# A change to a kernel

A Trainium2 kernel in raw Bass. Each change is traced through the code before it is run; then its result is given, and at the end why.

## The inputs

From the reference program:

~~~python
kernel_name = 'mk_xattn_seq_d2_seqx_r4_a7b5fe'
~~~

The reference program's inputs, by name, type and shape:

~~~text
x: float32 [16, 128, 512]
ctx_2048: float32 [16, 128, 512]
mask_1x1xSxS2_fc1: float32 [1, 1, 128, 128]
mask_Bx1xSxS2_ff1: float32 [16, 1, 128, 128]
mask_BxS2_bf1: bool [16, 128]
L0_xattn_ln1_s: float32 [512]
L0_xattn_ln1_b: float32 [512]
L0_xattn_w_qkv: float32 [512, 1536]
L0_xattn_b_qkv: float32 [1536]
L0_xattn_w_ao: float32 [512, 512]
L0_xattn_b_ao: float32 [512]
L0_xattn_ln2_s: float32 [512]
L0_xattn_ln2_b: float32 [512]
L0_xattn_w_q: float32 [512, 512]
L0_xattn_b_q: float32 [512]
L0_xattn_w_kv: float32 [512, 1024]
L0_xattn_b_kv: float32 [1024]
L0_xattn_w_co: float32 [512, 512]
L0_xattn_b_co: float32 [512]
L0_xattn_ln3_s: float32 [512]
L0_xattn_ln3_b: float32 [512]
L0_xattn_w1: float32 [512, 2048]
L0_xattn_b1: float32 [2048]
L0_xattn_w2: float32 [2048, 512]
L0_xattn_b2: float32 [512]
L1_xattn_Wq: float32 [512, 512]
L1_xattn_Wk: float32 [512, 512]
L1_xattn_Wv: float32 [512, 512]
L1_xattn_Wo: float32 [512, 512]
L1_xattn_ln_gamma: float32 [512]
L1_xattn_ln_beta: float32 [512]
L1_xattn_gate: float32 [1]
~~~

## The kernel

This version passes the check below. Parts that the changes do not touch are left out, as marked.

~~~python
from contextlib import ExitStack
import concourse.bass as bass
from concourse import mybir
NB, T, H = 16, 128, 512
NH, HD = 16, 32
KC = H // 128
GB = 2
GT = GB * T
NG = NB // GB
FF = 4 * H
NPAIR = FF // 256
SLOTS = 8
STG = 4
EPS = 1e-5
SCALE = float(HD) ** -0.5
GELU_A, GELU_C = 0.044715, 0.7978845608028654
UNITS = {"A": dict(q=0, k=1, v=2, o=3), "B": dict(q=4, k=5, v=6, o=7), "D": dict(k=16, v=17, q=18, o=19)}
W1_UNIT = [8, 10, 12, 14]
W2_UNIT = [9, 11, 13, 15]
COL = dict(ln1_s=0, ln1_b=4, ln2_s=8, ln2_b=12, ln3_s=16, ln3_b=20, lna_s=24, lna_b=28,
           A_q=32, A_k=36, B_q=40, B_k=44, b1=48)
NCOL = 48 + FF // 128
ROW = dict(A_v=0, A_o=1, B_v=2, B_o=3, C_o=4)
ROW_SLOT = dict(A_v=0, A_o=1, B_v=0, B_o=2, C_o=1)
class Mark:
    def __init__(self, counter, value):
        self.counter, self.value = counter, value
class Counter:
    def __init__(self, sem, strides):
        self.sem, self.n, self.strides = sem, 0, strides
class Marks:
    def __init__(self, nc, ctx):
        self.nc, self.ctx = nc, ctx
        self.counters, self.made = [], []
        self.loop = None
        self.waited = {}
    def counter(self, name, attention=0, hidden=0):
        c = Counter(self.ctx.enter_context(self.nc.semaphore(name)), dict(attention=attention, hidden=hidden))
        c.name = name
        self.counters.append(c)
        return c
    def now(self, *counters):
        return [Mark(c, c.n) for c in counters]
    def up(self, instruction, counter, by=1):
        instruction.then_inc(counter.sem, by)
        counter.n += by
        mark = Mark(counter, counter.n)
        if self.loop:
            self.made.append(mark)
        return mark
    def wait(self, engine, *marks):
        for mark in marks:
            if mark is None:
                continue
            c = mark.counter
            key = (engine.engine, c.name)
            if self.waited.get(key, 0) >= mark.value:
                continue
            self.waited[key] = mark.value
            value = mark.value
            if self.loop and c.strides[self.loop[1]]:
                self.moving.add(c.name)
                assert mark.value > 0, c.name
                value = self.loop[0] * c.strides[self.loop[1]] + value
            engine.wait_ge(c.sem, value)
    def run(self, kind, turns, body):
        before = {c.name: c.n for c in self.counters}
        with self.nc.Fori(0, turns) as i:
            self.loop, self.waited, self.made, self.moving = (i, kind), {}, [], set()
            body(i)
        for c in self.counters:
            grown = c.n - before[c.name]
            assert grown == c.strides[kind] or (grown == 0 and c.name not in self.moving), (c.name, kind, grown)
            c.n += grown * (turns - 1)
            for mark in self.made:
                if mark.counter is c:
                    mark.value += grown * (turns - 1)
        self.loop, self.waited, self.made = None, {}, []
def build(nc, x, enc, mask_a, mask_b, mask_d, weights, columns, rows, gate, ident_in, out):
    f32, f32r, u8 = mybir.dt.float32, mybir.dt.float32r, mybir.dt.uint8
    ALU, ACT, AX = mybir.AluOpType, mybir.ActivationFunctionType, mybir.AxisListType
    pe, dve, act, pool, sp = nc.tensor, nc.vector, nc.scalar, nc.gpsimd, nc.sync
    ctx = ExitStack()
    with ctx:
        def sb(name, shape, dt=f32):
            return ctx.enter_context(nc.sbuf_tensor(name, shape, dt))
        whi = sb("weights_hi", [128, SLOTS, KC, H], f32r)
        wlo = sb("weights_lo", [128, SLOTS, KC, H], f32r)
        raw = sb("weights_raw", [128, STG, H])
# ... lines 90 to 93 left out
        qT = sb("qT", [128, 2, KC, GT])
        kT = sb("kT", [128, 2, KC, GT])
        vv = sb("v", [128, 2, GB, H])
        prob = sb("prob", [128, 2, NH * T])
        probT = sb("probT", [128, 2, 512])
        lnx = sb("ln_tile", [128, 2, H])
        res = sb("residual", [128, 2, H])
        msk = sb("mask", [128, 2, T])
        mbias = sb("mask_bias", [128, 2, T])
        mrow = sb("mask_rows", [128, 2, T], u8)
        cols = sb("columns", [128, NCOL])
        brow = sb("bias_rows", [128, 3, H])
        ident = sb("identity", [128, 128])
# ... lines 107 to 113 left out
        gatec = sb("gate", [128, 2])
        ps = ctx.enter_context(nc.psum_tensor("psum", [128, 8, 512], f32))
        S_BANK = 0
        T_BANK = 4
        U_BANK = 6
        xs = [x] + [nc.dram_tensor(f"stream{n}", (NB * T, H), f32, kind="Internal").ap() for n in (1, 2, 3)] + [out]
        m = Marks(nc, ctx)
        up, wait = m.up, m.wait
        c_const = m.counter("constants_loaded")
        c_power = m.counter("minus_half_set")
        c_small = m.counter("constants_made")
        c_raw = [m.counter(f"raw{k}_loaded", attention=16) for k in range(STG)]
        c_whi = m.counter("w_hi", attention=4)
        c_wlo = m.counter("w_lo", attention=4)
        c_wld = m.counter("w_lo_by_dve")
        c_lnx = [m.counter(f"ln_tile{t}_loaded", attention=32, hidden=32) for t in range(2)]
        c_rawx = [m.counter(f"raw_tile{t}_loaded", attention=32) for t in range(2)]
# ... lines 131 to 164 left out
        c_x = m.counter("stream_updated", attention=4, hidden=4)
# ... lines 166 to 174 left out
        for c, by in [(c, 1) for c in (c_pv, c_o, c_tr, c_scores, c_exp, c_rt, c_x, c_clo, c_pta, c_ptd)] + [(c, 16) for c in c_store]:
            sp.sem_inc(c.sem, by)
            c.n += by
        bank_free = [[] for _ in range(8)]
        at = {}
        def get(key):
            return at.get(key)
        for dst, src in ((ident[:, :], ident_in), (cols[:, :], columns), (gatec[:, 0:1], gate.to_broadcast([128, 1])),
                         (msk[:, 0, :], mask_a)):
            const = up(sp.dma_start(dst, src), c_const, 16)
        def load_bias_row(name):
            return up(sp.dma_start(brow[:, ROW_SLOT[name], :], rows[ROW[name]:ROW[name] + 1, :].to_broadcast([128, H])), c_const, 16)
        pool.memset(power[:, :], -0.5).then_inc(c_power.sem, 1)
        pool.wait_ge(c_power.sem, 1)
        for name in ("A_v", "A_o", "B_o"):
            const = load_bias_row(name)
        def fixed(engine):
            if m.loop:
                engine.nop(nofuse=True)
        def load_tile(t, src, row, counter):
            wait(sp, get(("lnx free", t)))
            at["lnx", t] = up(sp.dma_start(lnx[:, t, :], src[bass.ds(row, T), :]), counter[t], 16)
        def load_weight(unit, chunk, buf):
            wait(sp, get(("raw free", buf)))
            at["raw", buf] = up(sp.dma_start(raw[:, buf, :], weights[unit, chunk, :, :]) if isinstance(unit, int)
                                else sp.dma_start(raw[:, buf, :], weights[bass.ds(unit, 1), chunk, :, :].rearrange("a p n -> (a p) n")),
                                c_raw[buf], 16)
        def split_weight(slot, chunk, buf, by=pool, counter=None):
            if isinstance(slot, int):
                dst_hi, dst_lo = whi[:, slot, chunk, :], wlo[:, slot, chunk, :]
            else:
                dst_hi, dst_lo = (w[:, bass.ds(slot, 1), chunk, :].rearrange("p a n -> p (a n)") for w in (whi, wlo))
            free = None if m.loop else get(("slot free", slot))
            wait(act, at["raw", buf], free)
            hi = up(act.activation(dst_hi, raw[:, buf, :], ACT.Copy), c_whi)
            wait(by, hi, at["raw", buf])
            at["w"] = at["w", slot if isinstance(slot, int) else "loop"] = at["raw free", buf] = up(
                by.tensor_tensor(dst_lo, raw[:, buf, :], dst_hi.bitcast(f32), ALU.subtract), counter or c_wlo)
        def statistics():
            for t in range(GB):
                wait(dve, at["lnx", t], get("xhat"))
                a = up(dve.bn_stats(stats[:, t, :], lnx[:, t, :]), c_stat)
            for t in range(GB):
                wait(dve, a)
                fixed(dve)
                b = up(dve.bn_aggr(mv[:, t, :], stats[:, t, :]), c_stat)
            wait(pool, b)
            fixed(pool)
            c = up(pool.tensor_scalar(rstd[:, :], mv[:, :, 1], EPS, None, ALU.add), c_rstd)
            wait(pool, c)
            at["rstd"] = up(pool.tensor_tensor(rstd[:, :], rstd[:, :], power[:, :], ALU.pow), c_rstd)
        def normalise():
            for t in range(GB):
                wait(dve, at["rstd"])
                at["xhat"] = at["tile", t] = up(dve.tensor_scalar(
                    lnx[:, t, :], lnx[:, t, :], mv[:, t, 0:1], rstd[:, t:t + 1], ALU.subtract, ALU.mult), c_xhat)
        def fill_transpose(t, ln):
            wait(pe, at["tile", t] if ln else at["lnx", t], *bank_free[T_BANK + t])
            for c in range(KC):
                last = pe.transpose(ps[:, T_BANK + t, 128 * c:128 * c + 128], lnx[:, t, 128 * c:128 * c + 128], ident[:, :])
            at["ft", t] = up(last, c_ft if ln else c_fr)
        def fill_split(t, ln, buf, ln_name):
            hi, lo = (v[:, buf, :, T * t:T * t + T] for v in (xhi, xlo))
            src = ps[:, T_BANK + t, :].rearrange("p (c n) -> p c n", c=KC)
            free = at.get(("inputs free", buf))
            if ln:
                y = lnx[:, t, :].rearrange("p (c n) -> p c n", c=KC)
                g0, b0 = COL[ln_name + "_s"], COL[ln_name + "_b"]
                wait(act, at["ft", t])
                for c in range(KC):
                    last = act.activation(y[:, c, :], src[:, c, :], ACT.Identity, bias=cols[:, b0 + c:b0 + c + 1],
                                          scale=cols[:, g0 + c:g0 + c + 1])
                done = up(last, c_y)
                bank_free[T_BANK + t] = [done]
                wait(dve, done, free)
                a = up(dve.tensor_copy(hi, y), c_fhi)
                wait(pool, a, free)
                b = up(pool.tensor_tensor(lo, y, hi.bitcast(f32), ALU.subtract), c_flo)
                at["lnx free", t] = b
            else:
                at["lnx free", t] = at["ft", t]
                wait(act, at["ft", t], free)
                a = up(act.activation(hi, src, ACT.Copy), c_rhi)
                wait(dve, a, free)
                b = up(dve.tensor_tensor(lo, src, hi.bitcast(f32), ALU.subtract), c_rlo)
                bank_free[T_BANK + t] = [b]
            at["inputs", buf, t] = b
            at["inputs hi", buf, t] = a
        def project(phase, name, half, g_par, buf, bank, parts=(0, 1)):
            slot = UNITS[phase][name] % SLOTS
            if 0 in parts:
                wait(pe, *[at["inputs", buf, t] for t in (range(GB) if name != "v" else [half])], *bank_free[bank])
            for part in parts:
                if name == "v":
                    tok = slice(T * half, T * half + T)
                    todo = [(c, ps[:, bank, :], a[:, buf, c, tok], w[:, slot, c, :], 3 * c + n)
                            for c in range(2 * part, 2 * part + 2) for n, (a, w) in enumerate(((xhi, whi), (xhi, wlo), (xlo, whi)))]
                else:
                    o = slice(128 * (2 * half + part), 128 * (2 * half + part) + 128)
                    todo = [(c, ps[:, bank, GT * part:GT * part + GT], w[:, slot, c, o], a[:, buf, c, :], 3 * c + n)
                            for c in range(KC) for n, (w, a) in enumerate(((whi, xhi), (whi, xlo), (wlo, xhi)))]
                for c, dst, stationary, moving, n in todo:
                    last = pe.matmul(dst, stationary, moving, start=n == 0, stop=n == 3 * KC - 1)
            if 1 not in parts:
                return
            done = up(last, c_u)
            at["inputs free", buf] = at["slot free", slot] = done
            if name == "v":
                old = get(("v free", g_par))
                if phase == "D":
                    wait(act, done, old)
                    e = up(act.activation(vv[:, g_par, half, :], ps[:, bank, :], ACT.Copy), c_uv)
                else:
                    wait(dve, done, old)
                    e = up(dve.tensor_tensor(vv[:, g_par, half, :], ps[:, bank, :], brow[:, ROW_SLOT[phase + "_v"], :], ALU.add), c_ud)
            else:
                dst = (qT if name == "q" else kT)[:, g_par, 2 * half:2 * half + 2, :]
                wait(act, done, get(("qk free", g_par)))
                if phase == "D":
                    e = up(act.activation(dst, ps[:, bank, :].rearrange("p (c n) -> p c n", c=2), ACT.Copy), c_ua)
                else:
                    col = COL[f"{phase}_{name}"] + 2 * half
                    for k in range(2):
                        last = act.activation(dst[:, k, :], ps[:, bank, GT * k:GT * k + GT], ACT.Identity,
                                              bias=cols[:, col + k:col + k + 1])
                    e = up(last, c_ua)
            at[name, g_par] = e
            bank_free[bank] = [e]
        def unit_list(phase):
            if phase == "A":
                return [("q", 0, None), ("q", 1, None), ("k", 0, None), ("k", 1, None), ("v", 0, None), ("v", 1, None)]
            return [("k", 0, 0), ("k", 1, 0), ("v", 0, 0), ("v", 1, 0), ("q", 0, 1), ("q", 1, 1)]
        def mask_bias(phase, b, par):
            if phase == "B":
                wait(dve, at["mask", par], get(("mask bias free", par)))
                at["mask bias", par] = up(dve.tensor_scalar(mbias[:, par, :], msk[:, par, :], 1.0, 10000.0, ALU.subtract, ALU.mult), c_mb)
            if phase == "D":
                row = mrow[:, par, :]
                wait(dve, at["mask", par], get(("mask bias free", par)))
                a = at["mask free", par] = up(dve.tensor_scalar(mbias[:, par, :], row, 1.0, 3e38, ALU.subtract, ALU.mult), c_mb)
                wait(dve, a)
                at["mask bias", par] = up(dve.tensor_scalar(mbias[:, par, :], mbias[:, par, :], 4.0, None, ALU.mult), c_mb2)
        def period(phase, b, k, prev, cur=True, units=None, fills=(), weight=None, extra=()):
            par, gp, half = k % 2, (k // 2) % 2, k % 2
            pp = 1 - par
            pgp, phalf = ((k - 1) // 2) % 2, (k - 1) % 2
            P, Pp = prob[:, par, :], prob[:, pp, :]
            heads = lambda v: v.rearrange("p (h n) -> p h n", n=T)
            if prev:
                pph, pb = prev
                wait(sp, get(("stored", pp)))
                at["res", pp] = up(sp.dma_start(res[:, pp, :], xs["ABCD".index(pph)][bass.ds(pb * T, T), :]), c_res[pp], 16)
            for t in range(GB if fills else 0):
                src, row, ln_name, buf = fills
                load_tile(t, src, row + t * T, c_lnx if ln_name else c_rawx)
            if weight:
                load_weight(weight[0], weight[2], k % STG)
            if cur:
                wait(pe, at["q", gp], at["k", gp], at["v", gp], *(f for j in range(4) for f in bank_free[j]))
                for c in range(KC):
                    for j in range(4):
                        r, tk = slice(32 * j, 32 * j + 32), slice(T * half, T * half + T)
                        last = pe.matmul(ps[:, S_BANK + j, T * c:T * c + T], qT[r, gp, c, tk], kT[r, gp, c, tk], start=True, stop=True)
                scores = up(last, c_scores)
# ... lines 339 to 342 left out
                for h in range(2):
                    s = slice(1024 * h, 1024 * h + 1024)
                    wait(dve, scores, at["mask bias", par if phase != "A" else 0], get(("prob free", par)), const)
                    other = (msk[:, par if phase == "B" else 0, :] if phase != "D" else mbias[:, par, :])
                    at["masked", h] = up(dve.scalar_tensor_tensor(
# ... lines 348 to 354 left out
                if phase != "D":
                    for h in range(2):
                        s = slice(1024 * h, 1024 * h + 1024)
                        wait(pool, at["masked", h], at["mask bias", par if phase == "B" else 0])
                        mb = mbias[:, par if phase == "B" else 0, :]
                        at["masked", h] = up(pool.tensor_tensor(heads(P[:, s]), heads(P[:, s]),
# ... lines 361 to 364 left out
            def row_max(h):
                wait(dve, at["masked", h], get(("max free", par)))
                at["max", h] = up(dve.tensor_reduce(negmax[:, par, 8 * h:8 * h + 8], heads(P[:, 1024 * h:1024 * h + 1024]),
                                                    AX.X, ALU.max, negate=True), c_max)
            def exps(q):
                wait(act, at["max", q // 2], at["masked", q // 2], get(("total free", par)))
                for s in range(4 * q, 4 * q + 4):
                    last = act.activation(P[:, T * s:T * s + T], P[:, T * s:T * s + T], ACT.Exp,
                                          bias=negmax[:, par, s:s + 1], accum_out=total[:, par, s:s + 1])
                at["exp"] = up(last, c_exp)
            def unit(n, bank, parts=(0, 1)):
                if units:
                    uph, lst, ugp = units
                    name, hf, buf = lst[n]
                    project(uph, name, hf, ugp, ugp if buf is None else buf, bank, parts)
            def transpose_prob(c):
                bank = T_BANK + c % 2
                wait(pe, at["prob", pp], *bank_free[bank])
                for j in range(4):
                    last = pe.transpose(ps[:, bank, T * j:T * j + T], Pp[:, T * (4 * j + c):T * (4 * j + c) + T], ident[:, :])
# ... lines 385 to 387 left out
                if c % 2 == 0:
                    wait(act, done, get(("probT free", 0)))
                    e = up(act.activation(probT[:, 0, :], ps[:, bank, :], ACT.Copy), c_pta)
                else:
                    wait(dve, done, get(("probT free", 1)))
                    e = up(dve.tensor_copy(probT[:, 1, :], ps[:, bank, :]), c_ptd)
                bank_free[bank] = [e]
                at["probT", c % 2] = e
            def times_v(c):
                wait(pe, at["probT", c % 2], *(bank_free[0] if c == 0 else []))
                for j in range(4):
                    o = (4 * c + j) * HD
                    last = pe.matmul(ps[32 * j:32 * j + 32, 0, T * c:T * c + T], vv[:, pgp, phalf, o:o + HD],
                                     probT[:, c % 2, T * j:T * j + T], start=True, stop=True)
                at["pv"] = at["probT free", c % 2] = up(last, c_pv)
                if c == KC - 1 and phalf == 1:
                    at["v free", pgp] = at["pv"]
            def context_split():
                wait(act, at["pv"], get("ctx free"))
                a = up(act.activation(chi[:, 0, :], ps[:, 0, :], ACT.Copy), c_chi)
                wait(dve, a, get("ctx free"))
                at["ctx"] = up(dve.tensor_tensor(clo[:, 0, :], ps[:, 0, :], chi[:, 0, :].bitcast(f32), ALU.subtract), c_clo)
                bank_free[0] = [at["ctx"]]
# ... lines 411 to 414 left out
            if prev:
                transpose_prob(0)
                transpose_prob(1)
            if cur:
                row_max(0)
                exps(0)
            unit(1, U_BANK + 1)
            if cur:
                row_max(1)
            if prev:
                times_v(0)
                times_v(1)
                transpose_prob(2)
                transpose_prob(3)
            if normal:
                normalise()
            if cur:
                exps(1)
            unit(2, U_BANK, parts=(0,))
            if prev:
                times_v(2)
                times_v(3)
                context_split()
            unit(2, U_BANK, parts=(1,))
            if cur:
                exps(2)
            for t in range(GB if fills else 0):
                fill_transpose(t, normal)
                fill_split(t, normal, fills[3], fills[2])
            if cur:
                exps(3)
            if prev:
                slot = UNITS[pph]["o"] % SLOTS
                if pph != "D":
                    wait(pool, at["res", pp], const)
                    resb = up(pool.tensor_tensor(res[:, pp, :], res[:, pp, :], brow[:, ROW_SLOT[pph + "_o"], :], ALU.add), c_resb)
                wait(pe, at["ctx"], *bank_free[U_BANK + 1])
                n = 0
                for c in range(KC):
# ... lines 454 to 458 left out
                if pph != "D":
                    wait(dve, done, resb)
                    e = up(dve.tensor_tensor(res[:, pp, :], ps[:, U_BANK + 1, :], res[:, pp, :], ALU.add), c_x)
                else:
                    wait(dve, done, at["res", pp])
                    e = up(dve.scalar_tensor_tensor(res[:, pp, :], ps[:, U_BANK + 1, :], gatec[:, 1:2], res[:, pp, :],
                                                    ALU.mult, ALU.add), c_x)
                bank_free[U_BANK + 1] = [e]
                wait(sp, e)
                at["stored", pp] = up(sp.dma_start(xs["ABCD".index(pph) + 1][bass.ds(pb * T, T), :], res[:, pp, :]), c_store[pp], 16)
            if cur:
# ... lines 470 to 474 left out
                for h in range(2):
                    s = slice(1024 * h, 1024 * h + 1024)
                    rb = rtotal[:, par, 8 * h:8 * h + 8].unsqueeze(2).to_broadcast([128, 8, T])
                    at["prob", par] = up(dve.tensor_tensor(heads(P[:, s]), heads(P[:, s]), rb, ALU.mult), c_prob)
            if weight:
                split_weight(weight[1], weight[2], k % STG)
            for f in extra:
                f()
        def load_mask(phase, b, k):
            p, row = (k + 1) % 2, bass.ds((b + 1) * T, T)
            wait(sp, get(("mask free", p)))
            if phase == "B":
                ins = sp.dma_start(msk[:, p, :], mask_b[row, :])
            else:
                ins = sp.dma_start(mrow[:, p, :], mask_d[:, row].to_broadcast([128, T]))
            at["mask", p] = up(ins, c_mload[p], 16)
        def weight_now(units, chunks=range(KC)):
            todo = [(u, c) for u in units for c in chunks]
            for n, (u, c) in enumerate(todo):
                load_weight(u, c, n % STG)
                split_weight(u % SLOTS, c, n % STG)
        def attention(phase, first_prev, last_units, kv, q, next_kv, weights_from, weights_after, last_fills):
            lst = unit_list(phase)
            def step(b, k, i=None):
                odd = k % 2
                gp_next = (k // 2 + 1) % 2
                fills = ()
                if odd:
                    buf = (k // 2) % 2 if phase == "A" else 0
                    fills = (kv[0], (b - 1 + 2 * GB) * T, kv[1], buf)
                elif phase != "A":
                    fills = (q[0], (b + GB) * T, q[1], 1)
                weight = None
                if weights_from is not None:
                    u = b // 4 if i is None else i + (k == 0)
                    weight = (u + weights_from, u + weights_from % SLOTS, k)
                return dict(units=(phase, lst[3 * odd:3 * odd + 3], gp_next), fills=fills, weight=weight)
            if first_prev is None:
                pv, o, tr, sc, ex, rt = m.now(c_pv, c_o, c_tr, c_scores, c_exp, c_rt)
                at.update({("probT free", 0): pv, ("probT free", 1): pv, "ctx free": o, ("prob free", 1): tr,
                           ("v free", 1): pv, ("qk free", 1): sc, ("max free", 1): ex, ("total free", 1): rt})
                at["stored", 0], at["stored", 1] = m.now(*c_store)
                finished = {U_BANK + 1: m.now(c_x), 0: m.now(c_clo), T_BANK: m.now(c_pta), T_BANK + 1: m.now(c_ptd)}
            if phase == "B":
                at["mask free", 1], at["mask bias free", 1] = m.now(c_masked, c_biased)
            if phase == "D":
                at["mask bias free", 1], = m.now(c_masked)
                at["mask free", 1], = m.now(c_mb)
                load_mask("D", -1, 3)
            period(phase, 0, 0, first_prev, **step(0, 0))
            if first_prev is None:
                for bank, marks in finished.items():
                    bank_free[bank] = bank_free[bank] + marks
            if weights_from is not None:
                for slot in range(weights_from % SLOTS, weights_from % SLOTS + 4):
                    wait(act, get(("slot free", slot)))
                    wait(pool, get(("slot free", slot)))
            def body(i):
                for k in (1, 2, 3, 4):
                    b = i * 4 + k
                    period(phase, b, k % 4, (phase, i * 4 + (k - 1)), **step(b, k % 4, i))
            m.run("attention", 3, body)
            kw = step(13, 1)
            kw["fills"] = next_kv
            period(phase, 13, 1, (phase, 12), **kw)
            if phase == "A":
                wait(sp, *m.now(c_ud))
                b_v = load_bias_row("B_v")
                wait(dve, b_v)
            for b in (14, 15):
                kw = step(b, b % 4)
                kw["units"], kw["fills"] = None, last_fills[b - 14]
                if last_units:
                    wait(pe, at["w"])
                    kw["units"] = (last_units, unit_list(last_units)[3 * (b - 14):3 * (b - 14) + 3], 0)
                if weights_after:
                    kw["extra"] = [lambda u=weights_after[b - 14]: weight_now([u])]
                period(phase, b, b % 4, (phase, b - 1), **kw)
            wait(pe, at["w"])
        hx = lambda n: prob[:, 0, 512 * (n % 4):512 * (n % 4) + 512]
        hw = lambda n: prob[:, 1, 512 * (n % 4):512 * (n % 4) + 512]
        def pair(g, gp, jp, cur=True, ahead=1, last=2):
            bank = U_BANK + jp % 2
            if cur:
                slot = W1_UNIT[jp // 2] % SLOTS
                wait(pe, at["inputs", gp, 0], at["inputs", gp, 1], *bank_free[bank], None if m.loop else get(("w", slot)))
                for e in range(2):
                    o = slice(128 * (2 * (jp % 2) + e), 128 * (2 * (jp % 2) + e) + 128)
                    n = 0
                    for c in range(KC):
                        for w, a in ((whi, xhi), (whi, xlo), (wlo, xhi)):
                            mm = pe.matmul(ps[:, bank, GT * e:GT * e + GT], w[:, slot, c, o], a[:, gp, c, :],
                                           start=n == 0, stop=n == 3 * KC - 1)
                            n += 1
                h = at["slot free", slot] = at["inputs free", gp] = up(mm, c_h)
            if ahead:
                q = (jp - 1) % 4
                wait(act, at["tanh in", q])
                th = up(act.activation(hw(q), hw(q), ACT.Tanh, scale=GELU_A * GELU_C), c_th)
            if cur:
                wait(act, h, get(("hx free", jp % 4)))
                for e in range(2):
                    col = COL["b1"] + 2 * jp + e
                    ins = act.activation(hx(jp)[:, GT * e:GT * e + GT], ps[:, bank, GT * e:GT * e + GT], ACT.Identity,
                                         bias=cols[:, col:col + 1])
                x_ = up(ins, c_hx)
                bank_free[bank] = [x_]
                wait(act, x_, get(("hw free", jp % 4)))
                sq = up(act.activation(hw(jp), hx(jp), ACT.Square), c_sq)
            if ahead:
                wait(dve, th, at["hx", q])
                y = up(dve.scalar_tensor_tensor(hw(q), hw(q), 1.0, hx(q), ALU.add, ALU.mult), c_gy)
                at["hx free", q] = y
                gb = (jp - 1) % 2
                wait(dve, y, get(("gelu free", gb)))
                ghi = up(dve.tensor_scalar(chi[:, gb, :], hw(q), 0.5, None, ALU.mult), c_ghi)
            if cur:
                wait(dve, sq, x_)
                at["tanh in", jp % 4] = up(dve.scalar_tensor_tensor(hw(jp), hw(jp), 1.0 / GELU_A, hx(jp), ALU.add, ALU.mult), c_in)
                at["hx", jp % 4] = x_
            if ahead:
                wait(dve, ghi, get(("gelu free", gb)))
                at["gelu", gb] = at["hw free", q] = up(dve.scalar_tensor_tensor(
                    clo[:, gb, :], hw(q), 0.5, chi[:, gb, :].bitcast(f32), ALU.mult, ALU.subtract), c_glo)
            if last:
                j2, g2 = (jp - 2) % NPAIR, gp if jp >= 2 else 1 - gp
                slot, gb = W2_UNIT[j2 // 2] % SLOTS, jp % 2
                for t in range(GB):
                    acc = 2 * g2 + t
                    wait(pe, at["gelu ready", gb], *(bank_free[acc] if j2 == 0 else []), None if m.loop else get(("w", slot)))
                    n = 0
                    for e in range(2):
                        tok = slice(GT * e + T * t, GT * e + T * t + T)
                        for a, w in ((chi, whi), (chi, wlo), (clo, whi)):
                            mm = pe.matmul(ps[:, acc, :], a[:, gb, tok], w[:, slot, 2 * (j2 % 2) + e, :],
                                           start=j2 == 0 and n == 0, stop=j2 == NPAIR - 1 and n == 5)
                            n += 1
                at["gelu free", gb] = at["slot free", slot] = up(mm, c_w2)
            if ahead:
                at["gelu ready", (jp - 1) % 2] = at["gelu", (jp - 1) % 2]
        def mlp_out(g, g2):
            done = at["gelu free", 1]
            for t in range(GB):
                wait(pool, at["res", t])
                rb = up(pool.tensor_tensor(res[:, t, :], res[:, t, :], brow[:, ROW_SLOT["C_o"], :], ALU.add), c_resb)
                wait(dve, done, rb)
                e = up(dve.tensor_tensor(res[:, t, :], ps[:, 2 * g2 + t, :], res[:, t, :], ALU.add), c_x)
                bank_free[2 * g2 + t] = [e]
                wait(sp, e)
                at["stored", t] = up(sp.dma_start(xs[3][bass.ds(g * GT + t * T, T), :], res[:, t, :]), c_store[t], 16)
        def mlp_residual(g):
            for t in range(GB):
                wait(sp, at["stored", t])
                at["res", t] = up(sp.dma_start(res[:, t, :], xs[2][bass.ds(g * GT + t * T, T), :]), c_res[t], 16)
        def group(g, gp, fills, first=False, weights=None):
            for jp in range(NPAIR):
                if jp == 0 and not first:
                    mlp_residual(g - 1)
                if jp == 0:
                    src, row, ln_name, buf = fills
                    for t in range(GB):
                        load_tile(t, src, row + t * T, c_lnx)
                pair(g, gp, jp, ahead=not (first and jp == 0), last=not (first and jp < 2))
                if jp == 1 and not first:
                    mlp_out(g - 1, 1 - gp)
                if jp == 2:
                    statistics()
                if jp == 3:
                    normalise()
                if jp == 4:
                    for t in range(GB):
                        fill_transpose(t, True)
                        fill_split(t, True, buf, ln_name)
                if weights and jp in weights:
                    weight_now([weights[jp]])
        for t in range(GB):
            load_tile(t, x, t * T, c_lnx)
        wait(dve, const)
        at["mask bias", 0] = up(dve.tensor_scalar(mbias[:, 0, :], msk[:, 0, :], 1.0, 10000.0, ALU.subtract, ALU.mult), c_small)
        wait(act, const)
        tanh = up(act.activation(gatec[:, 1:2], gatec[:, 0:1], ACT.Tanh), c_small)
        wait(dve, tanh)
        wait(pe, const)
        def weight_start(unit):
            for c in range(KC):
                load_weight(unit, c, c)
            for c in range(KC):
                split_weight(unit % SLOTS, c, c, by=dve, counter=c_wld)
        weight_start(0)
        for g in range(2):
            if g:
                for t in range(GB):
                    load_tile(t, x, (GB * g + t) * T, c_lnx)
            statistics()
            normalise()
            for t in range(GB):
                fill_transpose(t, True)
                fill_split(t, True, g, "ln1")
            if g == 0:
                weight_start(1)
                weight_start(2)
        for n, (name, hf, _) in enumerate(unit_list("A")):
            wait(pe, at["w", UNITS["A"][name]])
            project("A", name, hf, 0, 0, U_BANK + n % 2)
        weight_start(3)
        wait(pe, at["w"])
        attention("A", None, "B", (x, "ln1"), None, (enc, 0, None, 0), 4, None,
                  [(xs[1], 0, "ln2", 1), (enc, GT, None, 0)])
        load_mask("B", -1, 3)
        attention("B", ("A", NB - 1), None, (enc, None), (xs[1], "ln2"), (xs[2], 0, "ln3", 0), 8, [12, 13],
                  [(), ()])
        period("B", NB, 0, ("B", NB - 1), cur=False)
        weight_now([14, 15])
        wait(sp, *m.now(c_resb))
        wait(pool, load_bias_row("C_o"))
        group(0, 0, (xs[2], GT, "ln3", 1), first=True)
        at["stored", 0], at["stored", 1] = m.now(*c_store)
        def body(i):
            for k in (1, 2):
                group(i * 2 + k, k % 2, (xs[2], (i * 2 + (k + 1)) * GT, "ln3", (k + 1) % 2))
        m.run("hidden", 3, body)
        group(NG - 1, 1, (enc, 0, "lna", 0), weights={3: 16, 4: 17, 5: 18, 7: 19})
# ... lines 697 to 699 left out
        pair(NG, 0, 0, cur=False)
        pair(NG, 0, 1, cur=False, ahead=False)
# ... lines 702 to 705 left out
        for n, (name, hf, buf) in enumerate(unit_list("D")):
            wait(pe, at["w", UNITS["D"][name] % SLOTS])
            project("D", name, hf, 0, buf, U_BANK + n % 2)
        for t in range(GB):
            load_tile(t, enc, GT + t * T, c_lnx)
        statistics()
        normalise()
        for t in range(GB):
            fill_transpose(t, True)
            fill_split(t, True, 0, "lna")
        wait(pe, at["w"])
        attention("D", None, None, (enc, "lna"), (xs[3], None), (), None, None, [(), ()])
        period("D", NB, 0, ("D", NB - 1), cur=False)
        for p in range(2):
            wait(sp, at["stored", p])
def kernel(x, ctx_2048, mask_1x1xSxS2_fc1, mask_Bx1xSxS2_ff1, mask_BxS2_bf1, **p):
    import numpy as np
    import concourse.bacc as bacc
    from concourse.bass_utils import run_bass_kernel_spmd
    a = {k.removeprefix("L0_xattn_").replace("L1_xattn_", "L1_"): np.asarray(v) for k, v in p.items()}
    def unit(w, r, c):
        return w[H * r:H * r + H, H * c:H * c + H].reshape(KC, 128, H)
    blocks = [unit(a["w_qkv"], 0, 0), unit(a["w_qkv"], 0, 1), unit(a["w_qkv"], 0, 2), unit(a["w_ao"], 0, 0),
# ... lines 729 to 733 left out
    columns = np.concatenate([v.reshape(-1, 128).T for v in (
        a["ln1_s"], a["ln1_b"], a["ln2_s"], a["ln2_b"], a["ln3_s"], a["ln3_b"], a["L1_ln_gamma"], a["L1_ln_beta"],
        b_qkv[:H], b_qkv[H:2 * H], a["b_q"], b_kv[:H], a["b1"])], axis=1)
# ... lines 737 to 739 left out
        mask_a=np.asarray(mask_1x1xSxS2_fc1).reshape(T, T), mask_b=np.asarray(mask_Bx1xSxS2_ff1).reshape(NB * T, T),
        mask_d=np.asarray(mask_BxS2_bf1).reshape(1, NB * T).view(np.uint8),
        weights=np.stack(blocks), columns=columns, rows=rows, gate=a["L1_gate"].reshape(1, 1),
        ident=np.eye(128, dtype=np.float32))
    nc = bacc.Bacc("TRN2", target_bir_lowering=False, num_devices=1, dynamic_dma_scratch_size=1024)
    arrays = {f"{k}_in": np.ascontiguousarray(v) for k, v in arrays.items()}
    args = [nc.dram_tensor(k, v.shape, mybir.dt.from_np(v.dtype), kind="ExternalInput").ap() for k, v in arrays.items()]
    args.append(nc.dram_tensor("result", (NB * T, H), mybir.dt.float32, kind="ExternalOutput").ap())
# ... lines 748 to 751 left out
~~~

## The check

Each version is built for the chip and then run in the instruction-level simulator with its race detector on. The run must end, and the outputs must be finite and agree with the reference within bounds. A version can fail by a data race, a semaphore race, a deadlock, NaN or inf, wrong values, a read of memory that it has not written, or a refusal by the build. The simulator fills memory that was never written with NaN and refuses most reads of bytes that still belong to an earlier tile. The race detector takes semaphore waits and drains, with what follows from them, as order. Queue order serves between TensorE's matmuls and transposes, except in the row-tile case below; on another engine it does not order a compute instruction's write after an earlier compute instruction's read, whatever the distance. It also counts as data races, when nothing orders them, two engines on one PSUM bank and 32-partition quadrant, reads included; two matmuls from different row tiles of one tiling mode into one bank and quadrant; and two Pool instructions in which different Q7 cores both read or both write the same 16 partitions, the cores being counted from each operand's start partition. A wait on an engine's compute instruction covers its earlier compute instructions. Most reads of SBUF or PSUM bytes last written under another tensor's name are refused, padding included.

## Change 1, to the kernel above

~~~diff
--- before.py
+++ after.py
@@ -119,7 +119,9 @@
         xs = [x] + [nc.dram_tensor(f"stream{n}", (NB * T, H), f32, kind="Internal").ap() for n in (1, 2, 3)] + [out]
         m = Marks(nc, ctx)
         up, wait = m.up, m.wait
+        c_first = m.counter("identity_and_columns_loaded")
         c_const = m.counter("constants_loaded")
+        c_start = [m.counter(f"unit{u}_of_start_loaded") for u in (1, 2)]
         c_power = m.counter("minus_half_set")
         c_small = m.counter("constants_made")
         c_raw = [m.counter(f"raw{k}_loaded", attention=16) for k in range(STG)]
@@ -179,15 +181,10 @@
         at = {}
         def get(key):
             return at.get(key)
-        for dst, src in ((ident[:, :], ident_in), (cols[:, :], columns), (gatec[:, 0:1], gate.to_broadcast([128, 1])),
-                         (msk[:, 0, :], mask_a)):
-            const = up(sp.dma_start(dst, src), c_const, 16)
         def load_bias_row(name):
             return up(sp.dma_start(brow[:, ROW_SLOT[name], :], rows[ROW[name]:ROW[name] + 1, :].to_broadcast([128, H])), c_const, 16)
         pool.memset(power[:, :], -0.5).then_inc(c_power.sem, 1)
         pool.wait_ge(c_power.sem, 1)
-        for name in ("A_v", "A_o", "B_o"):
-            const = load_bias_row(name)
         def fixed(engine):
             if m.loop:
                 engine.nop(nofuse=True)
@@ -314,7 +311,7 @@
                 a = at["mask free", par] = up(dve.tensor_scalar(mbias[:, par, :], row, 1.0, 3e38, ALU.subtract, ALU.mult), c_mb)
                 wait(dve, a)
                 at["mask bias", par] = up(dve.tensor_scalar(mbias[:, par, :], mbias[:, par, :], 4.0, None, ALU.mult), c_mb2)
-        def period(phase, b, k, prev, cur=True, units=None, fills=(), weight=None, extra=()):
+        def period(phase, b, k, prev, cur=True, units=None, fills=(), weight=None, pieces=(), hidden=()):
             par, gp, half = k % 2, (k // 2) % 2, k % 2
             pp = 1 - par
             pgp, phalf = ((k - 1) // 2) % 2, (k - 1) % 2
@@ -329,6 +326,15 @@
                 load_tile(t, src, row + t * T, c_lnx if ln_name else c_rawx)
             if weight:
                 load_weight(weight[0], weight[2], k % STG)
+            pieces = list(pieces)
+            for n, piece in enumerate(pieces):
+                load_weight(*piece, n)
+            def split_piece(n):
+                if n < len(pieces):
+                    split_weight(pieces[n][0] % SLOTS, pieces[n][1], n)
+            def ride(place):
+                if place in hidden:
+                    hidden[place]()
             if cur:
                 wait(pe, at["q", gp], at["k", gp], at["v", gp], *(f for j in range(4) for f in bank_free[j]))
                 for c in range(KC):
@@ -418,6 +424,8 @@
             if cur:
                 row_max(0)
                 exps(0)
+            split_piece(0)
+            ride("early")
             unit(1, U_BANK + 1)
             if cur:
                 row_max(1)
@@ -430,6 +438,8 @@
                 normalise()
             if cur:
                 exps(1)
+            split_piece(1)
+            ride("middle")
             unit(2, U_BANK, parts=(0,))
             if prev:
                 times_v(2)
@@ -438,11 +448,14 @@
             unit(2, U_BANK, parts=(1,))
             if cur:
                 exps(2)
+            split_piece(2)
+            ride("before output")
             for t in range(GB if fills else 0):
                 fill_transpose(t, normal)
                 fill_split(t, normal, fills[3], fills[2])
             if cur:
                 exps(3)
+            split_piece(3)
             if prev:
                 slot = UNITS[pph]["o"] % SLOTS
                 if pph != "D":
@@ -478,8 +491,7 @@
                     at["prob", par] = up(dve.tensor_tensor(heads(P[:, s]), heads(P[:, s]), rb, ALU.mult), c_prob)
             if weight:
                 split_weight(weight[1], weight[2], k % STG)
-            for f in extra:
-                f()
+            ride("late")
         def load_mask(phase, b, k):
             p, row = (k + 1) % 2, bass.ds((b + 1) * T, T)
             wait(sp, get(("mask free", p)))
@@ -493,7 +505,7 @@
             for n, (u, c) in enumerate(todo):
                 load_weight(u, c, n % STG)
                 split_weight(u % SLOTS, c, n % STG)
-        def attention(phase, first_prev, last_units, kv, q, next_kv, weights_from, weights_after, last_fills):
+        def attention(phase, first_prev, last_units, kv, q, next_kv, weights_from, last_fills, last_steps=({}, {})):
             lst = unit_list(phase)
             def step(b, k, i=None):
                 odd = k % 2
@@ -533,7 +545,9 @@
                 for k in (1, 2, 3, 4):
                     b = i * 4 + k
                     period(phase, b, k % 4, (phase, i * 4 + (k - 1)), **step(b, k % 4, i))
+            wait(pe, at["w"])
             m.run("attention", 3, body)
+            split_in_loop = at["w"]
             kw = step(13, 1)
             kw["fills"] = next_kv
             period(phase, 13, 1, (phase, 12), **kw)
@@ -545,14 +559,12 @@
                 kw = step(b, b % 4)
                 kw["units"], kw["fills"] = None, last_fills[b - 14]
                 if last_units:
-                    wait(pe, at["w"])
+                    wait(pe, split_in_loop)
                     kw["units"] = (last_units, unit_list(last_units)[3 * (b - 14):3 * (b - 14) + 3], 0)
-                if weights_after:
-                    kw["extra"] = [lambda u=weights_after[b - 14]: weight_now([u])]
-                period(phase, b, b % 4, (phase, b - 1), **kw)
-            wait(pe, at["w"])
-        hx = lambda n: prob[:, 0, 512 * (n % 4):512 * (n % 4) + 512]
-        hw = lambda n: prob[:, 1, 512 * (n % 4):512 * (n % 4) + 512]
+                period(phase, b, b % 4, (phase, b - 1), **kw, **last_steps[b - 14])
+        hidden_x, hidden_w = (v[:, :, :, :].rearrange("p g c n -> p (g c n)") for v in (qT, kT))
+        hx = lambda n: hidden_x[:, 512 * (n % 4):512 * (n % 4) + 512]
+        hw = lambda n: hidden_w[:, 512 * (n % 4):512 * (n % 4) + 512]
         def pair(g, gp, jp, cur=True, ahead=1, last=2):
             bank = U_BANK + jp % 2
             if cur:
@@ -585,7 +597,7 @@
                 wait(dve, th, at["hx", q])
                 y = up(dve.scalar_tensor_tensor(hw(q), hw(q), 1.0, hx(q), ALU.add, ALU.mult), c_gy)
                 at["hx free", q] = y
-                gb = (jp - 1) % 2
+                gb = jp % 2
                 wait(dve, y, get(("gelu free", gb)))
                 ghi = up(dve.tensor_scalar(chi[:, gb, :], hw(q), 0.5, None, ALU.mult), c_ghi)
             if cur:
@@ -598,9 +610,9 @@
                     clo[:, gb, :], hw(q), 0.5, chi[:, gb, :].bitcast(f32), ALU.mult, ALU.subtract), c_glo)
             if last:
                 j2, g2 = (jp - 2) % NPAIR, gp if jp >= 2 else 1 - gp
-                slot, gb = W2_UNIT[j2 // 2] % SLOTS, jp % 2
+                slot, gb = W2_UNIT[j2 // 2] % SLOTS, (jp - 1) % 2
                 for t in range(GB):
-                    acc = 2 * g2 + t
+                    acc = 2 * (1 - g2) + t
                     wait(pe, at["gelu ready", gb], *(bank_free[acc] if j2 == 0 else []), None if m.loop else get(("w", slot)))
                     n = 0
                     for e in range(2):
@@ -611,37 +623,38 @@
                             n += 1
                 at["gelu free", gb] = at["slot free", slot] = up(mm, c_w2)
             if ahead:
-                at["gelu ready", (jp - 1) % 2] = at["gelu", (jp - 1) % 2]
+                at["gelu ready", jp % 2] = at["gelu", jp % 2]
         def mlp_out(g, g2):
-            done = at["gelu free", 1]
+            done = at["gelu free", 0]
             for t in range(GB):
                 wait(pool, at["res", t])
                 rb = up(pool.tensor_tensor(res[:, t, :], res[:, t, :], brow[:, ROW_SLOT["C_o"], :], ALU.add), c_resb)
                 wait(dve, done, rb)
-                e = up(dve.tensor_tensor(res[:, t, :], ps[:, 2 * g2 + t, :], res[:, t, :], ALU.add), c_x)
-                bank_free[2 * g2 + t] = [e]
+                e = up(dve.tensor_tensor(res[:, t, :], ps[:, 2 * (1 - g2) + t, :], res[:, t, :], ALU.add), c_x)
+                bank_free[2 * (1 - g2) + t] = [e]
                 wait(sp, e)
                 at["stored", t] = up(sp.dma_start(xs[3][bass.ds(g * GT + t * T, T), :], res[:, t, :]), c_store[t], 16)
         def mlp_residual(g):
             for t in range(GB):
                 wait(sp, at["stored", t])
                 at["res", t] = up(sp.dma_start(res[:, t, :], xs[2][bass.ds(g * GT + t * T, T), :]), c_res[t], 16)
-        def group(g, gp, fills, first=False, weights=None):
-            for jp in range(NPAIR):
-                if jp == 0 and not first:
+        def group(g, gp, fills, start=0, weights=None):
+            first = start > 0
+            for jp in range(start, NPAIR):
+                if jp == 0:
                     mlp_residual(g - 1)
-                if jp == 0:
+                if jp == start:
                     src, row, ln_name, buf = fills
                     for t in range(GB):
                         load_tile(t, src, row + t * T, c_lnx)
-                pair(g, gp, jp, ahead=not (first and jp == 0), last=not (first and jp < 2))
+                pair(g, gp, jp)
                 if jp == 1 and not first:
                     mlp_out(g - 1, 1 - gp)
-                if jp == 2:
+                if jp == (2 if not first else 4):
                     statistics()
-                if jp == 3:
+                if jp == (3 if not first else 5):
                     normalise()
-                if jp == 4:
+                if jp == (4 if not first else 6):
                     for t in range(GB):
                         fill_transpose(t, True)
                         fill_split(t, True, buf, ln_name)
@@ -649,45 +662,75 @@
                     weight_now([weights[jp]])
         for t in range(GB):
             load_tile(t, x, t * T, c_lnx)
+        for c in range(KC):
+            at["raw", c] = up(act.dma_start(raw[:, c, :], weights[0, c, :, :]), c_raw[c], 16)
+        whole = [up(act.dma_start(prob[:, u - 1, :].rearrange("p (c n) -> p c n", c=KC), weights[u].rearrange("c p n -> p c n")),
+                    c_start[u - 1], 16) for u in (1, 2)]
+        for dst, src in ((ident[:, :], ident_in), (cols[:, :], columns)):
+            first = up(sp.dma_start(dst, src), c_first, 16)
+        for dst, src in ((gatec[:, 0:1], gate.to_broadcast([128, 1])), (msk[:, 0, :], mask_a)):
+            up(sp.dma_start(dst, src), c_const, 16)
+        for name in ("A_v", "A_o", "B_o"):
+            const = load_bias_row(name)
+        def split_start(unit):
+            src = prob[:, unit - 1, :].rearrange("p (c n) -> p c n", c=KC)
+            for c in range(KC):
+                wait(act, whole[unit - 1])
+                hi = up(act.activation(whi[:, unit, c, :], src[:, c, :], ACT.Copy), c_whi)
+                wait(pool, hi, whole[unit - 1])
+                at["w"] = at["w", unit] = at["prob free", unit - 1] = up(
+                    pool.tensor_tensor(wlo[:, unit, c, :], src[:, c, :], whi[:, unit, c, :].bitcast(f32), ALU.subtract), c_wlo)
+        wait(act, first)
+        wait(pe, first)
+        statistics()
+        normalise()
+        for c in range(KC):
+            split_weight(0, c, c, by=dve, counter=c_wld)
+        for t in range(GB):
+            fill_transpose(t, True)
+            fill_split(t, True, 0, "ln1")
+        for t in range(GB):
+            load_tile(t, x, (GB + t) * T, c_lnx)
+        for c in range(KC):
+            load_weight(3, c, c)
         wait(dve, const)
         at["mask bias", 0] = up(dve.tensor_scalar(mbias[:, 0, :], msk[:, 0, :], 1.0, 10000.0, ALU.subtract, ALU.mult), c_small)
+        for n, (name, hf, _) in enumerate(unit_list("A")):
+            if hf == 0 and name != "q":
+                split_start(UNITS["A"][name])
+            wait(pe, at["w", UNITS["A"][name]])
+            project("A", name, hf, 0, 0, U_BANK + n % 2)
+            if (name, hf) == ("k", 1):
+                statistics()
+                normalise()
+                for t in range(GB):
+                    fill_transpose(t, True)
+                    fill_split(t, True, 1, "ln1")
+        for c in range(KC):
+            split_weight(3, c, c, by=dve, counter=c_wld)
         wait(act, const)
         tanh = up(act.activation(gatec[:, 1:2], gatec[:, 0:1], ACT.Tanh), c_small)
         wait(dve, tanh)
-        wait(pe, const)
-        def weight_start(unit):
-            for c in range(KC):
-                load_weight(unit, c, c)
-            for c in range(KC):
-                split_weight(unit % SLOTS, c, c, by=dve, counter=c_wld)
-        weight_start(0)
-        for g in range(2):
-            if g:
-                for t in range(GB):
-                    load_tile(t, x, (GB * g + t) * T, c_lnx)
-            statistics()
-            normalise()
-            for t in range(GB):
-                fill_transpose(t, True)
-                fill_split(t, True, g, "ln1")
-            if g == 0:
-                weight_start(1)
-                weight_start(2)
-        for n, (name, hf, _) in enumerate(unit_list("A")):
-            wait(pe, at["w", UNITS["A"][name]])
-            project("A", name, hf, 0, 0, U_BANK + n % 2)
-        weight_start(3)
         wait(pe, at["w"])
-        attention("A", None, "B", (x, "ln1"), None, (enc, 0, None, 0), 4, None,
-                  [(xs[1], 0, "ln2", 1), (enc, GT, None, 0)])
+        attention("A", None, "B", (x, "ln1"), None, (enc, 0, None, 0), 4, [(xs[1], 0, "ln2", 1), (enc, GT, None, 0)])
         load_mask("B", -1, 3)
-        attention("B", ("A", NB - 1), None, (enc, None), (xs[1], "ln2"), (xs[2], 0, "ln3", 0), 8, [12, 13],
-                  [(), ()])
-        period("B", NB, 0, ("B", NB - 1), cur=False)
-        weight_now([14, 15])
+        def hidden_first(jp):
+            wait(act, get(("qk free", jp // 2)))
+            pair(0, 0, jp, ahead=False, last=False)
+        attention("B", ("A", NB - 1), None, (enc, None), (xs[1], "ln2"), (xs[2], 0, "ln3", 0), 8, [(), ()],
+                  [dict(hidden={"middle": lambda: hidden_first(0)}),
+                   dict(hidden={"early": lambda: pair(0, 0, 1, ahead=False, last=False),
+                                "middle": lambda: pair(0, 0, 1, cur=False, last=False)},
+                        pieces=[(12, c) for c in range(KC)])])
+        period("B", NB, 0, ("B", NB - 1), cur=False, pieces=[(13, c) for c in range(KC)],
+               hidden={"early": lambda: hidden_first(2), "before output": lambda: hidden_first(3)})
         wait(sp, *m.now(c_resb))
         wait(pool, load_bias_row("C_o"))
-        group(0, 0, (xs[2], GT, "ln3", 1), first=True)
+        at["gelu free", 0] = at["ctx free"]
+        pair(0, 0, 2, cur=False)
+        pair(0, 0, 3, cur=False)
+        group(0, 0, (xs[2], GT, "ln3", 1), start=4, weights={4: 14, 5: 15})
+        wait(pe, at["w"])
         at["stored", 0], at["stored", 1] = m.now(*c_store)
         def body(i):
             for k in (1, 2):
@@ -714,7 +757,7 @@
             fill_transpose(t, True)
             fill_split(t, True, 0, "lna")
         wait(pe, at["w"])
-        attention("D", None, None, (enc, "lna"), (xs[3], None), (), None, None, [(), ()])
+        attention("D", None, None, (enc, "lna"), (xs[3], None), (), None, [(), ()])
         period("D", NB, 0, ("D", NB - 1), cur=False)
         for p in range(2):
             wait(sp, at["stored", p])
~~~

### Trace

1. The hunks in order.
- Counters: adds `c_first` and two `c_start`, none with loop strides.
- Prologue constants: the loads move later; ident and columns count on `c_first`, the rest on `c_const`.
- `period`: `extra` goes; `pieces` (loads into `raw` buffers 0..3, four `split_piece` calls) and `hidden` (`ride` callbacks) come in.
- `attention`: `weights_after` goes; `wait(pe, at["w"])` moves from the end to before `m.run`; `split_in_loop` is new.
- `hx`/`hw`: move from `prob` to `qT`/`kT`.
- `pair`, `mlp_out`: the `gb` parity and the accumulator banks `2 * (1 - g2) + t` flip.
- `group`: takes `start`.
- Start: units 1 and 2 are staged in `prob`, unit 0 through ACT DMAs, unit 3 through `load_weight`.
- Attention calls: B gets rides and pieces 12 and 13; the first four W1 pairs ride inside B's last periods.
- Attention D: only the argument list changes.

2. Start: are identity, columns and constants landed before use? `wait(act, first)` and `wait(pe, first)` stand before `fill_transpose`, and `first` is the mark of 32 on `c_first`, the sum of both loads. The A_v bias row and mask go through `wait(dve, const)`, placed before the projections, with `const` the last of five loads on `c_const`. Partial counts are never waited on. The Trainium skill's page on DMA says only the full count means landed, and the full count is what is asked for.

3. Start: `raw` buffers. Unit 0's chunk c goes by `act.dma_start` to buffer c, and `at["raw", c]` is set. `split_weight(0, c, c, by=dve...)` waits on it and sets `at["raw free", c]`; `load_weight(3, c, c)` waits on that. One load per buffer is outstanding at a time. Ordered.

4. Start: `prob` as staging. `split_start(1)` reads `prob[:, 0]`, `split_start(2)` reads `prob[:, 1]`, after `whole[u-1]`. Then `at.update` in `attention` replaces `("prob free", 1)` by the `c_tr` mark. Does DVE's write of `prob[:, 1]` in period 1 still follow Pool's read? In period 0 the row maximum on DVE waits `at["masked", h]`, a Pool instruction issued after those splits, and a wait on it covers the earlier Pool work. ACT's read precedes Pool's through `hi`. Closed.

5. Moved PE waits. In A, periods 14 and 15 project with slots 4, 5 and 6; units 4 to 6 and chunk 0 of 7 were split by the loop's end, and `wait(pe, split_in_loop)` covers them. Slot 7 (B_o) gets chunks 1..3 in periods 13..15; B's `wait(pe, at["w"])` before `m.run` uses a later Pool mark, and the first output with slot 7 is inside the loop. Good.
In B, `last_units` is None, so PE has no direct wait at period 14, and `get(("w", 0))` is a stale mark of unit 0. Does `pair(0, 0, 0)` read unit 8 unordered? Unit 8 was split in period 0 and loop trip 0. PE's `transpose_prob` in period 14 waits on DVE's `at["prob", pp]` of period 13, which follows Pool's masked add of period 13, after all loop splits. Covered.

6. `hx`/`hw` on `qT`/`kT`: each flattens to 2*4*256 = 2048 columns; pairs 0 and 1 use gp 0, pairs 2 and 3 gp 1. Period 14 has gp = (2//2)%2 = 1, so gp 0 was last read by period 13's scores; `hidden_first(0)` waits `("qk free", 0)`. Where that mark is set lies in left-out lines. Pairs 2 and 3 run in period NB, after 15's scores, with the wait on gp 1. Nothing adverse is seen.

7. The gelu buffers: `pair(0, 0, 1, cur=False)` in period 15 writes `chi[:, 1]`, while `context_split` uses `chi[:, 0]`. The next, pair 2 `cur=False`, writes buffer 0 after `at["gelu free", 0] = at["ctx free"]`. Consistent with `(jp - 1) % 2` in the reader: jp 2 reads buffer 1.

8. Pieces in B's period 15. `last_steps[1]` gives `pieces=[(12, c) for c in range(KC)]`, four pieces. Does `step(15, 3)` also give a weight? `weights_from` is 8, i is None, `u = b // 4` = 3, so `weight = (11, 3, 3)`. `kw` keeps it; only units and fills are replaced. So in this period:
- `load_weight(weight[0], weight[2], k % STG)` is `load_weight(11, 3, 3)`: a DMA of unit 11 chunk 3 to `raw[:, 3, :]`.
- then `for n, piece in enumerate(pieces): load_weight(*piece, n)`, whose last call is `load_weight(12, 3, 3)`: a DMA of unit 12 chunk 3 to the same `raw[:, 3, :]`.

9. Is there an order between these two? `load_weight` does `wait(sp, get(("raw free", buf)))`. `("raw free", 3)` was last set by a split of buffer 3, in loop trip 2 at b = 11. The split of unit 11 chunk 3 stands at the end of period 15, not yet traced when piece 3 is loaded, so the mark is that old one. Buffers 0, 1 and 2 wait on splits of periods 12, 13 and 14; none concerns the DMA in flight to buffer 3. No wait on `c_raw[3]` by SP exists. Both DMAs are issued from SP; the Trainium skill's DMA page says two DMAs through the same engine are not ordered, and only the completion semaphore orders them. So two writes to the same 128 x 2048 bytes are unordered.

10. Consequence in values as well. `at["raw", 3]` now holds the second mark, so `split_piece(3)` and then `split_weight(3, 3, 3)` both read whatever survives; slot 3 chunk 3 would hold unit 12 chunk 3 in place of unit 11's, spoiling the hidden layer's second matrix. The waits ask for both increments, so no ambiguous semaphore count is met.

11. Period NB with pieces 13: `weight` is None there, and buffers 0..3 have their `raw free` from period 15's splits. Clean. Group's `weights={4: 14, 5: 15}`: slots 6 and 7 are waited through `("w", slot)` and `slot free`; slot 7's last mark may lie in lines 454 to 458, left out.

12. Weighing: no earlier fault was found in the start or phase A. The double load into `raw[:, 3, :]` in B's last period is certain on every schedule, and the race detector meets it at the DMA writes, before the outputs are compared. Wrong values would follow behind it. The forecast is a data race.

Verdict before the run: it fails with a data race (chance of passing: 4 in 100).

### Result

The version failed with a data race.

~~~text
RaceCondition: Single-core race (core 0)
WRITE(weights_raw) without proper synchronization with prior op WRITE(weights_raw) that updates raw3_loaded to 160, but this WRITE only waited on raw3_loaded >= 144. Both are SDMA packets (numbered per (queue, engine) ring, over the whole run, in the order their producers registered them): prior is packets on HWDGE queue of SP (qSPDynamicHW) engines 0,1,2,3,4,5,6,7,8,9,10,11,12,13,14,15 (#170 on engine 0); current is packets on HWDGE queue of SP (qSPDynamicHW) engines 0,1,2,3,4,5,6,7,8,9,10,11,12,13,14,15 (#174 on engine 0): same ring (engine 0), but no packet from #170 up to (not including) # [cut]
Prior Instruction I-5026 :  SP DMACopy wait:S[w_lo]>=36 out=[dt.float32@weights_raw_set+1536:[[2048, 128], [1, 512]]] in=[dt.float32@weights_in_set+3080192:[[512, 128], [1, 512]]] queue=qSPDynamicHW mode=Copy oob_is_err=True cce_op=AluOpType.bypass single_packet=False ant_dge_precooked=True  update:S[raw3_loaded]+=16
Current Instruction I-5033 :  SP DMACopy out=[dt.float32@weights_raw_set+1536:[[2048, 128], [1, 512]]] in=[dt.float32@weights_in_set+3342336:[[512, 128], [1, 512]]] queue=qSPDynamicHW mode=Copy oob_is_err=True cce_op=AluOpType.bypass single_packet=False ant_dge_precooked=True  update:S[raw3_loaded]+=16
~~~

## Trying a fix

Steps 8 and 9 found it: I-5026 fills `weights_raw` offset 1536, buffer 3, with block 47 (unit 11, chunk 3), and I-5033 overwrites it with block 51 (unit 12, chunk 3), having waited only for 144 of 160. The message's ring explanation is cut. Chunk 3 must load after unit 11's split or elsewhere.

~~~diff
--- before.py
+++ after.py
@@ -721,6 +721,7 @@
                   [dict(hidden={"middle": lambda: hidden_first(0)}),
                    dict(hidden={"early": lambda: pair(0, 0, 1, ahead=False, last=False),
-                                "middle": lambda: pair(0, 0, 1, cur=False, last=False)},
-                        pieces=[(12, c) for c in range(KC)])])
+                                "middle": lambda: pair(0, 0, 1, cur=False, last=False),
+                                "late": lambda: weight_now([12], [3])},
+                        pieces=[(12, c) for c in range(KC - 1)])])
         period("B", NB, 0, ("B", NB - 1), cur=False, pieces=[(13, c) for c in range(KC)],
                hidden={"early": lambda: hidden_first(2), "before output": lambda: hidden_first(3)})
~~~

Buffer 3 keeps unit 11's chunk until its split. `ride("late")` then loads unit 12's chunk 3 into buffer 0 after piece 0's split, and period NB waits for that buffer again. Slot 4 still gets all four chunks, and `pair` at 4 waits for the last. No loop count or space changes. The remaining risk is a second fault in the moved hidden pairs, which rest partly on left-out lines. Chance of passing: 82 in 100.

The patched version passed the check.

The run confirms that the reported race is gone and no other is found; the patched version was not run on a chip. The patch cures the fault: period 15 now loads buffer 3 only once, and `weight_now([12], [3])` takes buffer 0, which piece 0's split has freed. It gives up the early load of one chunk, whose split now stands at the period's end. No other printed call has both `weight` and four pieces, so no further place needs mending.

## Why change 1 failed

One issuing engine does not order a DMA's write after an earlier DMA's write, as the Trainium skill's DMA page says; a wait by SP for the first one's completion semaphore, or for work that has waited for it, orders them, and here it did neither. Before the change, `extra` called `weight_now` after the period's own split, so `raw free` already held the right mark.

A chip would be harmed (not run): both splits wait for the second load, so even writes landing in order give slot 3 chunk 3 unit 12's data.

The trace in hindsight. The forecast was right. Steps 8 and 9 decided it, and the message names exactly their pair of loads. Recounted, two details are false, without weight for the verdict. Step 5 calls `get(("w", 0))` a mark of unit 0, but B's period 0 splits with the integer slot 0, so it is the mark of unit 8 chunk 0; it still covers only that chunk, and the order that the step finds through `transpose_prob` holds. Step 11 has slot 7 waited through `("w", slot)`, but its first read by PE as unit 15 is in the hidden loop, where that wait is `None`; the `wait(pe, at["w"])` after `group(0, 0, ...)` covers it. Step 6 rested partly on left-out lines for where `("qk free", 0)` is set, and step 11 for the last mark of slot 7; the patched version keeps the code of both places and passed, so in the simulator those doubts are settled. The wrong values of step 10 were not reached by the failing run; they follow from the code.

To carry over. When extra loads through a shared ring of staging buffers are added to a step, list every load the step already issues and check that no buffer is loaded again before the code has traced the split that frees it, since the wait otherwise uses an older mark.
